# A change to a kernel

A Trainium2 kernel in raw Bass. Each change is traced through the code before it is run; then its result is given, and at the end why.

## The inputs

From the reference program:

~~~python
kernel_name = 'mk_dlrm_tower_d1_rec_r8_011a5e'
~~~

The reference program's inputs, by name, type and shape:

~~~text
r_dense_output: float32 [2048, 128]
ids: int32 [2048, 26]
tbl_0: float32 [1000, 128]
tbl_1: float32 [1250, 128]
tbl_2: float32 [12500, 128]
tbl_3: float32 [1250, 128]
tbl_4: float32 [125000, 128]
tbl_5: float32 [1250, 128]
tbl_6: float32 [12500, 128]
tbl_7: float32 [1000, 128]
tbl_8: float32 [1000, 128]
tbl_9: float32 [1250, 128]
tbl_10: float32 [1000, 128]
tbl_11: float32 [12500, 128]
tbl_12: float32 [1250, 128]
tbl_13: float32 [12500, 128]
tbl_14: float32 [1000, 128]
tbl_15: float32 [1250, 128]
tbl_16: float32 [12500, 128]
tbl_17: float32 [1000, 128]
tbl_18: float32 [1000, 128]
tbl_19: float32 [1000, 128]
tbl_20: float32 [12500, 128]
tbl_21: float32 [1250, 128]
tbl_22: float32 [1000, 128]
tbl_23: float32 [1000, 128]
tbl_24: float32 [1250, 128]
tbl_25: float32 [1000, 128]
W_top1: float32 [607, 512]
b_top1: float32 [512]
W_top2: float32 [512, 256]
b_top2: float32 [256]
W_top3: float32 [256, 1]
~~~

## The kernel

This version passes the check below. Lines that stand in the diff are not repeated here, as marked.

~~~python
from contextlib import ExitStack
# ... lines 2 to 9 stand in the diff
P = 128
# ... lines 11 to 17 stand in the diff
K_MAX = (F - 1) // 2
PAIRS = F * (F - 1) // 2
ZC = 3
# ... lines 21 to 36 stand in the diff
SKIPPED = 2
BANKS = 2
def group_turn(i, u, g):
    if isinstance(i, int) and i == 0:
        return SKIPPED + u * NG + g
    return i * (2 * TURNS) + (u * TURNS + (g + 1 if g else 0))
def pairs_turn(i, u, last=False):
    return i * (2 * TURNS) + (2 * TURNS + u if last else (u + 2) * TURNS + 1)
def turn_bank(u, g, first):
    return group_turn(0, u, g) % BANKS if first else (u * TURNS + (g + 1 if g else 0)) % BANKS
def pairs_bank(u, last):
    return pairs_turn(0, u, last) % BANKS
def pair_rows():
    first = {}
    n = D
    for a in range(F):
        for b in range(a + 1, F):
            first[a, b] = n
            n += 1
    rows = []
    for k in range(1, K_MAX + 1):
        for f in range(F):
# ... lines 59 to 75 stand in the diff
        def psum(name, shape):
            return ctx.enter_context(nc.psum_tensor(name, shape, F32))
# ... lines 78 to 99 stand in the diff
        z = sb("z", [P, 2, F + K_MAX, SUB], F32)
# ... lines 101 to 108 stand in the diff
        mlp_ps = psum("mlp_ps", [P, 512])[:, 0:N]
        ids_in = [sem(f"ids_in{u}") for u in range(2)]
        rows_in = [[sem(f"rows_in{u}_{g}") for g in range(NG)] for u in range(2)]
        ids_b_in = sem("ids_b_in")
        staged_in = sem("staged_in")
        zt_in = sem("zt_in")
        table_in = [sem(f"table_in{o}") for o in range(NS)]
        w1z_in = sem("w1z_in")
        w1ab_in = sem("w1ab_in")
        mlp_in = sem("mlp_in")
        y_out = sem("y_out")
        pool_passed = sem("pool_passed")
        sp_passed = sem("sp_passed")
        ident_zero = sem("ident_zero")
        ident_done = sem("ident_done")
        row_i_done = sem("row_i_done")
# ... lines 125 to 132 stand in the diff
        ids_s_done = sem("ids_s_done")
        onehot_done = sem("onehot_done")
        picked = sem("picked")
        pick_taken = sem("pick_taken")
        grammed = sem("grammed")
# ... lines 138 to 146 stand in the diff
            def load_ids(i, u):
                sp.dma_start(idx[:, u, :], ids_fetched[bass.ds(i * N + u * P, P), :])\
                    .then_inc(ids_in[u], 16)
            def load_ids_b(i):
                sp.dma_start(ids_b[:, :, :], ids_selected[:, bass.ds(i * N, N)]
                             .rearrange("(a t) n -> a t n", a=1).to_broadcast([CR, NS, N]))\
                    .then_inc(ids_b_in, 16)
            def load_dense(i):
# ... lines 155 to 176 stand in the diff
                sp.sem_inc(sp_passed, 1)
                load_ids(i + 1, u)
            def next_dense(i):
                sp.wait_ge(staged_taken, i * 2 + 2)
                sp.sem_inc(sp_passed, 1)
                load_dense(i + 1)
            def next_ids_b(i):
                sp.wait_ge(ids_s_done, i + 2)
                sp.sem_inc(sp_passed, 1)
                load_ids_b(i + 2)
            def pair(i):
# ... lines 188 to 194 stand in the diff
            next_dense(0)
            next_ids(0, 1)
            next_ids_b(0)
            with sp.Fori(1, NP - 2) as i:
# ... lines 199 to 208 stand in the diff
            pool.memset(ident[:, :], 0.0).then_inc(ident_zero, 1)
# ... lines 210 to 216 stand in the diff
                    pool.wait_ge(ids_in[u], i * 16 + 16)
                    pool.sem_inc(pool_passed, 1)
                    for g, (a, b) in enumerate(GROUPS):
                        pool.wait_ge(turned, i * (2 * TURNS) + (u * TURNS + g + SKIPPED + 1))
                        pool.sem_inc(pool_passed, 1)
                        for s in range(a, b):
                            n = s - S0
                            pool.indirect_dma_start(
                                rows[:, u, n, :], None, tables[FETCHED[n]],
                                bass.IndirectOffsetOnAxis(ap=idx[:, u, n:n + 1], axis=0))\
                                .then_inc(rows_in[u][g], 16)
        @block.tensor
        def _(pe):
            def turn_rows(i, u, g, first=False):
                a, b = GROUPS[g]
                bank = turn_bank(u, g, first)
                pe.wait_ge(rows_in[u][g], i * (16 * (b - a)) + 16 * (b - a))
                pe.wait_ge(turn_taken, group_turn(i, u, g) + 1)
                for s in range(a, b):
                    t = pe.transpose(turn_ps[:, bank, (s - a) * P:(s - a + 1) * P],
                                     rows[:, u, s - S0, :], ident[:, :])
                t.then_inc(turned, 1)
            def gram_blocks(i, u, c):
                if c == 0:
                    pe.wait_ge(turn_taken, group_turn(i, u, NG - 1) + (BANKS + 1))
                    pe.wait_ge(staged_taken, i * 2 + (u + 1))
# ... lines 243 to 251 stand in the diff
            def turn_pairs(i, u, last=False):
                pe.wait_ge(pairs_done, i * 2 + (u + 1))
                pe.wait_ge(turn_taken, pairs_turn(i, u, last) + 1)
                flat = pairs[:, u, :, :].rearrange("p k f -> p (k f)")
                for c in range(ZC):
                    t = pe.transpose(turn_ps[0:ZK, pairs_bank(u, last), c * P:(c + 1) * P],
                                     flat[:, c * ZK:(c + 1) * ZK], ident[:, :])
                t.then_inc(turned, 1)
            def pick(i, o):
                pe.wait_ge(onehot_done, i * NS + (o + 1))
                pe.wait_ge(pick_taken, i * NS + (o + 1))
# ... lines 263 to 357 stand in the diff
                dve.tensor_copy(feat[:, u, :, 0:S0].rearrange("d p s -> d s p"),
                                staged[:, :, u * P:(u + 1) * P]).then_inc(staged_taken, 1)
            def place_rows(i, u, g, first=False):
                a, b = GROUPS[g]
                dve.wait_ge(turned, group_turn(i, u, g) + (rows_free + 1))
                dve.tensor_copy(feat[:, u, :, a:b].rearrange("d p s -> d s p"),
                                turn_ps[:, turn_bank(u, g, first), 0:(b - a) * P]
                                .rearrange("d (s p) -> d s p", p=P)).then_inc(turn_taken, 1)
            def make_z(i, u):
                dve.wait_ge(gram_taken, i * (2 * GRAMS) + ((u + 1) * GRAMS + 2))
                dve.transpose(z[:, u, 0:F, :], gram[:, u, :, :])
                dve.transpose(z[:, u, F:F + K_MAX, :], gram[:, u, 0:K_MAX, :]).then_inc(z_done, 1)
                dve.wait_ge(z_done, i * 2 + (u + 3))
                flat = z[:, u, :, :].rearrange("p g f -> p (g f)")
                diagonals = bass.AP(flat.tensor, flat.offset + SUB,
                                    [list(flat.ap[0]), [SUB, K_MAX], [SUB + 1, F]])
                dve.tensor_copy(pairs[:, u, :, :], diagonals).then_inc(pairs_done, 1)
            def place_pairs(i, u, last=False):
                dve.wait_ge(turned, pairs_turn(i, u, last) + (rows_free + 1))
                dve.tensor_copy(zt[0:ZK, 0:ZC, u * P:(u + 1) * P].rearrange("k c (j s) -> k c s j", s=QUADS),
                                turn_ps[0:ZK, pairs_bank(u, last), 0:ZC * P]
# ... lines 379 to 434 stand in the diff
                if c == 0:
                    act.wait_ge(z_done, i * 2 + (u + 1))
# ... lines 437 to 499 stand in the diff
    from concourse.bass_utils import run_bass_kernel_spmd as run
    a = {k: np.asarray(v) for k, v in inputs.items()}
    ids, w1 = a["ids"], a["W_top1"]
    arrays = {
        "dense_t": a["r_dense_output"].T,
        "ids_fetched": ids[:, FETCHED],
        "ids_selected": ids[:, SELECTED].T,
# ... lines 507 to 515 stand in the diff
    nc = bacc.Bacc("TRN2", target_bir_lowering=False, num_devices=1)
    ap = {k: nc.dram_tensor(k, v.shape, mybir.dt.from_np(v.dtype), kind="ExternalInput").ap()
          for k, v in arrays.items()}
    out = nc.dram_tensor("y_out_dram", (ids.shape[0], 1), F32, kind="ExternalOutput").ap()
    tower(nc, ap["dense_t"], ap["ids_fetched"], ap["ids_selected"],
          [ap[f"tbl_{f}"] for f in range(len(TABLE_ROWS))], ap["w1_pairs"], ap["w1_dense"],
          ap["w2"], ap["w3"], ap["b1"], ap["b2"], out)
    return run(nc, [arrays], core_ids=[0]).results[0]["y_out_dram"]
~~~

## The check

Each version is built for the chip and then run in the instruction-level simulator with its race detector on. The run must end, and the outputs must be finite and agree with the reference within bounds. A version can fail by a data race, a semaphore race, a deadlock, NaN or inf, wrong values, a read of memory that it has not written, or a refusal by the build. The simulator fills memory that was never written with NaN and refuses most reads of bytes that still belong to an earlier tile. The race detector takes semaphore waits and drains, with what follows from them, as order. Queue order serves between TensorE's matmuls and transposes, except in the row-tile case below; on another engine it does not order a compute instruction's write after an earlier compute instruction's read, whatever the distance. It also counts as data races, when nothing orders them, two engines on one PSUM bank and 32-partition quadrant, reads included; two matmuls from different row tiles of one tiling mode into one bank and quadrant; and two Pool instructions in which different Q7 cores both read or both write the same 16 partitions, the cores being counted from each operand's start partition. A wait on an engine's compute instruction covers its earlier compute instructions. Most reads of SBUF or PSUM bytes last written under another tensor's name are refused, padding included.

## Change 1, to the kernel above

~~~diff
--- before.py
+++ after.py
@@ -2,8 +2,9 @@
 import concourse.bass as bass
 from concourse import mybir
 F32 = mybir.dt.float32
-BF16 = mybir.dt.bfloat16
-I16 = mybir.dt.int16
+F32R = mybir.dt.float32r
+U32 = mybir.dt.uint32
+F16 = mybir.dt.float16
 I32 = mybir.dt.int32
 ALU = mybir.AluOpType
 ACT = mybir.ActivationFunctionType
@@ -11,7 +12,7 @@
 D = 128
 TABLE_ROWS = [1000, 1250, 12500, 1250, 125000, 1250, 12500, 1000, 1000, 1250, 1000, 12500, 1250,
               12500, 1000, 1250, 12500, 1000, 1000, 1000, 12500, 1250, 1000, 1000, 1250, 1000]
-SELECTED = [0, 7, 8, 10, 14]
+SELECTED = [0, 7, 8, 10, 14, 17, 18]
 FETCHED = [f for f in range(len(TABLE_ROWS)) if f not in SELECTED]
 SLOTS = [0] + [1 + f for f in SELECTED] + [1 + f for f in FETCHED]
 F = len(SLOTS)
@@ -21,16 +22,21 @@
 ZK = PAIRS // ZC
 SUB = 32
 QUADS = P // SUB
+GM = P - SUB + F
 ROWS = 1000
 CHUNKS = 8
 CR = ROWS // CHUNKS
-PARTS = 3
+PARTS = 2
+LEADING = 0xFFFFF000
+STAGES = 4
+RING = 3
 NS = len(SELECTED)
 NF = len(FETCHED)
 S0 = 1 + NS
-GROUP = 4
-GROUPS = [(s, min(s + GROUP, F)) for s in range(S0, F, GROUP)]
+GROUP_SIZES = [4, 4, 4, 4, 2, 1]
+GROUPS = [(S0 + sum(GROUP_SIZES[:g]), S0 + sum(GROUP_SIZES[:g + 1])) for g in range(len(GROUP_SIZES))]
 NG = len(GROUPS)
+assert GROUPS[-1][1] == F
 GRAMS = 4
 GB = SUB // GRAMS
 TURNS = NG + 1
@@ -59,17 +65,15 @@
             a, b = SLOTS[f], SLOTS[(f + k) % F]
             rows.append(first[min(a, b), max(a, b)])
     return rows
-def part_order():
-    return [(q, k - q) for k in range(NS + PARTS - 1) for q in range(PARTS) if 0 <= k - q < NS]
 def tower(nc, dense_t, ids_fetched, ids_selected, tables, w1_pairs, w1_dense, w2, w3, b1, b2, out):
     B = dense_t.shape[1]
     H1 = w1_dense.shape[2]
     H2 = w2.shape[1]
-    C1, C2 = H1 // P, H2 // P
+    C1 = H1 // P
     N = 2 * P
     NP = B // N
-    MLPS = C1 + C2 + 1
-    assert (C1, C2, GRAMS) == (4, 2, 4) and NS <= GRAMS + 1 and NG > GRAMS
+    ROW = CHUNKS * D
+    assert (C1, GRAMS, NG, NS) == (4, 4, 6, 7)
     with ExitStack() as ctx:
         def sb(name, shape, dt):
             return ctx.enter_context(nc.sbuf_tensor(name, shape, dt))
@@ -78,22 +82,21 @@
         def sem(name):
             return ctx.enter_context(nc.semaphore(name))
         ident = sb("ident", [P, P], F32)
-        row_i = sb("row_i", [CR, CHUNKS], I32)
-        row_id = sb("row_id", [CR, CHUNKS], F32)
+        row_i = sb("row_i", [CR, 1], I32)
+        row_id = sb("row_id", [CR, 1], F32)
         w1z = sb("w1z", [ZK, ZC, H1], F32)
         w1ab = sb("w1ab", [P, 2, H1], F32)
         w1d = sb("w1d", [P, H1], F32)
         w2s = sb("w2s", [P, C1, H2], F32)
-        w3s = sb("w3s", [P, C2], F32)
         b1s = sb("b1s", [P, C1], F32)
-        b2s = sb("b2s", [P, C2], F32)
-        rest = sb("rest", [CR, NS, CHUNKS * D], F32)
-        parts = sb("parts", [CR, NS, PARTS, CHUNKS * D], BF16)
+        w3s = sb("w3s", [P, H2], F32)
+        b2s = sb("b2s", [P, H2], F32)
+        parts = sb("parts", [CR, NS, PARTS, ROW], F32R)
         idx = sb("idx", [P, 2, NF], I32)
         rows = sb("rows", [P, 2, NF, D], F32)
         ids_b = sb("ids_b", [CR, NS, N], I32)
-        ids_s = sb("ids_s", [CR, NS, N], I16)
-        onehot = sb("onehot", [CR, NS, CHUNKS, N], BF16)
+        ids_s = sb("ids_s", [CR, NS, N], F16)
+        onehot = sb("onehot", [CR, RING, CHUNKS, N], F32R)
         staged = sb("staged", [P, S0, N], F32)
         feat = sb("feat", [P, 2, P, SUB], F32)
         gram = sb("gram", [P, 2, F, SUB], F32)
@@ -101,8 +104,14 @@
         pairs = sb("pairs", [P, 2, K_MAX, F], F32)
         zt = sb("zt", [P, ZC + 1, N], F32)
         h1 = sb("h1", [P, C1, N], F32)
-        h2 = sb("h2", [P, C2, N], F32)
-        y = sb("y", [1, B], F32)
+        h2 = sb("h2", [P, 2, H2], F32)
+        h2w = sb("h2w", [P, 2, H2], F32)
+        y = sb("y", [P, B // P], F32)
+        yt = sb("yt", [B // P, P], F32)
+        staging = feat[0:CR, 1, :, :].rearrange("p s f -> p (s f)")
+        tables_s = [staging[:, k * ROW:(k + 1) * ROW] for k in range(STAGES)]
+        leading = [z[0:CR, :, :, :].rearrange("p u g f -> p (u g f)")[:, k * ROW:(k + 1) * ROW]
+                   for k in range(2)]
         turn_ps = psum("turn_ps", [P, 2, 512])
         gram_ps = psum("gram_ps", [P, 2, GB * P])
         pick_ps = psum("pick_ps", [P, 512])[:, 0:N]
@@ -125,8 +134,9 @@
         row_id_done = sem("row_id_done")
         feat_zero = sem("feat_zero")
         w1d_done = sem("w1d_done")
-        act_part = sem("act_part")
-        dve_rest = sem("dve_rest")
+        leading_done = sem("leading_done")
+        high_done = sem("high_done")
+        low_done = sem("low_done")
         turned = sem("turned")
         turn_taken = sem("turn_taken")
         staged_taken = sem("staged_taken")
@@ -138,9 +148,16 @@
         gram_taken = sem("gram_taken")
         z_done = sem("z_done")
         pairs_done = sem("pairs_done")
-        layer = sem("layer")
-        layer_taken = sem("layer_taken")
+        hidden = sem("hidden")
+        hidden_taken = sem("hidden_taken")
+        second = sem("second")
+        second_taken = sem("second_taken")
+        scored = sem("scored")
+        y_turned = sem("y_turned")
+        yt_done = sem("yt_done")
         rows_free = TURNS * 2
+        def columns(half):
+            return slice(0, N) if half is None else slice(half * P, (half + 1) * P)
         block = ctx.enter_context(nc.Block())
         @block.sync
         def _(sp):
@@ -155,22 +172,29 @@
                 sp.dma_start(staged[:, 0, :], dense_t[:, bass.ds(i * N, N)]).then_inc(staged_in, 16)
             def load_zt(i):
                 sp.dma_start(zt[:, ZC, :], dense_t[:, bass.ds(i * N, N)]).then_inc(zt_in, 16)
-            for u in range(2):
-                load_ids(0, u)
-            for o in range(NS):
-                sp.dma_start(rest[:, o, :], tables[SELECTED[o]].rearrange("(r c) d -> r (c d)", c=CHUNKS))\
+            load_ids(0, 0)
+            load_ids_b(0)
+            def load_table(o):
+                sp.dma_start(tables_s[o % STAGES], tables[SELECTED[o]].rearrange("(r c) d -> r (c d)", c=CHUNKS))\
                     .then_inc(table_in[o], 16)
-            load_ids_b(0)
+            for o in range(STAGES):
+                load_table(o)
+                if o == 0:
+                    load_ids(0, 1)
             load_dense(0)
             load_zt(0)
-            sp.dma_start(w1z[:, :, :], w1_pairs.rearrange("(c k) n -> k c n", c=ZC)).then_inc(w1z_in, 16)
-            sp.dma_start(w1ab[:, :, :], w1_dense.rearrange("a k n -> k a n")).then_inc(w1ab_in, 16)
-            sp.dma_start(w2s[:, :, :], w2.rearrange("(c k) n -> k c n", c=C1)).then_inc(mlp_in, 16)
-            sp.dma_start(w3s[:, :], w3).then_inc(mlp_in, 16)
-            sp.dma_start(b1s[:, :], b1).then_inc(mlp_in, 16)
-            sp.dma_start(b2s[:, :], b2).then_inc(mlp_in, 16)
+            for o in range(STAGES, NS):
+                sp.wait_ge(low_done, o - STAGES + 1)
+                load_table(o)
             sp.wait_ge(ids_s_done, 1)
             load_ids_b(1)
+            sp.wait_ge(rows_in[0][NG // 2], 16 * (GROUPS[NG // 2][1] - GROUPS[NG // 2][0]))
+            sp.dma_start(w1ab[:, :, :], w1_dense.rearrange("a k n -> k a n")).then_inc(w1ab_in, 16)
+            sp.dma_start(w1z[:, :, :], w1_pairs.rearrange("(c k) n -> k c n", c=ZC)).then_inc(w1z_in, 16)
+            sp.dma_start(w2s[:, :, :], w2.rearrange("(c k) n -> k c n", c=C1)).then_inc(mlp_in, 16)
+            sp.dma_start(w3s[:, :], w3.to_broadcast([P, H2])).then_inc(mlp_in, 16)
+            sp.dma_start(b1s[:, :], b1).then_inc(mlp_in, 16)
+            sp.dma_start(b2s[:, :], b2.to_broadcast([P, H2])).then_inc(mlp_in, 16)
             last_group = 16 * (GROUPS[-1][1] - GROUPS[-1][0])
             def next_ids(i, u):
                 sp.wait_ge(rows_in[u][NG - 1], i * last_group + last_group)
@@ -188,7 +212,7 @@
                 next_ids(i, 0)
                 next_dense(i)
                 next_ids(i, 1)
-                sp.wait_ge(layer, i * MLPS - (MLPS - C1))
+                sp.wait_ge(hidden, i * C1)
                 sp.sem_inc(sp_passed, 1)
                 load_zt(i)
             next_ids(0, 0)
@@ -199,10 +223,10 @@
                 pair(i)
                 next_ids_b(i)
             pair(NP - 2)
-            sp.wait_ge(layer, (NP - 2) * MLPS + C1)
+            sp.wait_ge(hidden, (NP - 1) * C1)
             load_zt(NP - 1)
-            sp.wait_ge(layer_taken, NP * MLPS + 1)
-            sp.dma_start(out.rearrange("b a -> a b"), y[:, :]).then_inc(y_out, 16)
+            sp.wait_ge(yt_done, 1)
+            sp.dma_start(out.rearrange("(t p) a -> t (p a)", p=P), yt[:, :]).then_inc(y_out, 16)
             sp.wait_ge(y_out, 16)
         @block.gpsimd
         def _(pool):
@@ -210,7 +234,7 @@
             pool.wait_ge(ident_zero, 1)
             pool.affine_select(out=ident[:, :], in_=ident[:, :], compare_op=ALU.not_equal, fill=1.0,
                                base=0, pattern=[[-1, P]], channel_multiplier=1).then_inc(ident_done, 1)
-            pool.iota(row_i[:, :], pattern=[[1, CHUNKS]], base=0, channel_multiplier=CHUNKS)\
+            pool.iota(row_i[:, :], pattern=[[0, 1]], base=0, channel_multiplier=CHUNKS)\
                 .then_inc(row_i_done, 1)
             with pool.Fori(0, NP) as i:
                 for u in range(2):
@@ -243,9 +267,9 @@
                 pe.wait_ge(gram_taken, i * (2 * GRAMS) + (u * GRAMS + c + 1))
                 for k in range(GB):
                     j = c * GB + k
-                    m = pe.matmul(gram_ps[:, c % 2, k * P:k * P + QUADS * F]
+                    m = pe.matmul(gram_ps[0:GM, c % 2, k * P:k * P + QUADS * F]
                                   .rearrange("p (s g) -> p s g", s=QUADS),
-                                  feat[:, u, j * QUADS:(j + 1) * QUADS, :].rearrange("d s f -> d (s f)"),
+                                  feat[:, u, j * QUADS:(j + 1) * QUADS, :].rearrange("d s f -> d (s f)")[:, 0:GM],
                                   feat[:, u, j * QUADS:(j + 1) * QUADS, 0:F],
                                   start=True, stop=True)
                 m.then_inc(grammed, 1)
@@ -263,95 +287,170 @@
                 for c in range(CHUNKS):
                     for q in range(PARTS):
                         m = pe.matmul(pick_ps, parts[:, o, q, c * D:(c + 1) * D],
-                                      onehot[:, o, c, :], start=(c == 0 and q == 0),
+                                      onehot[:, o % RING, c, :], start=(c == 0 and q == 0),
                                       stop=(c == CHUNKS - 1 and q == PARTS - 1))
                 m.then_inc(picked, 1)
-            def mlp(i, n, last=False):
-                pe.wait_ge(layer_taken, i * MLPS + (n + 1))
+            def layer1(i, n, ps=mlp_ps, half=None, last=False):
+                x = columns(half)
                 if n == 0:
-                    pe.wait_ge(turn_taken, pairs_turn(i, 1, last) + (BANKS + 1))
+                    pe.wait_ge(turn_taken, pairs_turn(i, 0 if half == 0 else 1, last) + (BANKS + 1))
                     pe.wait_ge(zt_in, i * 16 + 16)
-                if n < C1:
-                    for c in range(ZC):
-                        pe.matmul(mlp_ps, w1z[:, c, n * P:(n + 1) * P], zt[0:ZK, c, :],
-                                  start=(c == 0), stop=False)
-                    h = pe.matmul(mlp_ps, w1d[:, n * P:(n + 1) * P], zt[:, ZC, :],
-                                  start=False, stop=True)
-                elif n < C1 + C2:
-                    m = n - C1
-                    for c in range(C1):
-                        h = pe.matmul(mlp_ps, w2s[:, c, m * P:(m + 1) * P], h1[:, c, :],
-                                      start=(c == 0), stop=(c == C1 - 1))
+                for c in range(ZC):
+                    pe.matmul(ps[:, x], w1z[:, c, n * P:(n + 1) * P], zt[0:ZK, c, x],
+                              start=(c == 0), stop=False)
+                pe.matmul(ps[:, x], w1d[:, n * P:(n + 1) * P], zt[:, ZC, x],
+                          start=False, stop=True).then_inc(hidden, 1)
+            def layer1_in_turn(i, n):
+                if n == 0:
+                    pe.wait_ge(second_taken, i * 2 + 1)
                 else:
-                    for c in range(C2):
-                        h = pe.matmul(mlp_ps[0:1, :], w3s[:, c:c + 1], h2[:, c, :],
-                                      start=(c == 0), stop=(c == C2 - 1))
-                h.then_inc(layer, 1)
+                    pe.wait_ge(hidden_taken, i * C1 + n)
+                layer1(i, n)
+            def layer2(i, u, ps=mlp_ps):
+                for c in range(C1):
+                    m = pe.matmul(ps, h1[:, c, u * P:(u + 1) * P], w2s[:, c, :],
+                                  start=(c == 0), stop=(c == C1 - 1))
+                m.then_inc(second, 1)
+            def layer2_in_turn(i, u):
+                if u == 0:
+                    pe.wait_ge(hidden_taken, i * C1 + C1)
+                else:
+                    pe.wait_ge(second_taken, i * 2 + 2)
+                layer2(i, u)
             pe.sem_inc(turned, rows_free + SKIPPED)
             pe.wait_ge(ident_done, 1)
-            order = part_order()
-            for k in range(max(NS, NG)):
-                if k < NG:
-                    turn_rows(0, 0, k, first=True)
-                if k < NS:
-                    pe.wait_ge(act_part, order.index((PARTS - 1, k)) + 1)
-                    pick(0, k)
+            for o in range(NS):
+                if o < NG:
+                    turn_rows(0, 0, o, first=True)
+                pe.wait_ge(high_done, o + 1)
+                pe.wait_ge(low_done, o + 1)
+                pick(0, o)
+            def pair(i, first=False):
+                gram_blocks(i, 0, 0)
+                turn_rows(i, 1, 0, first)
+                gram_blocks(i, 0, 1)
+                if not first:
+                    turn_pairs(i - 1, 1)
+                turn_rows(i, 1, 1, first)
+                gram_blocks(i, 0, 2)
+                if not first:
+                    layer1_in_turn(i - 1, 0)
+                turn_rows(i, 1, 2, first)
+                gram_blocks(i, 0, 3)
+                if not first:
+                    layer1_in_turn(i - 1, 1)
+                turn_rows(i, 1, 3, first)
+                pick(i + 1, 0)
+                if not first:
+                    layer1_in_turn(i - 1, 2)
+                turn_rows(i, 1, 4, first)
+                pick(i + 1, 1)
+                turn_rows(i, 1, 5, first)
+                if not first:
+                    layer1_in_turn(i - 1, 3)
+                gram_blocks(i, 1, 0)
+                pick(i + 1, 2)
+                turn_rows(i + 1, 0, 0)
+                gram_blocks(i, 1, 1)
+                turn_pairs(i, 0)
+                pick(i + 1, 3)
+                turn_rows(i + 1, 0, 1)
+                gram_blocks(i, 1, 2)
+                pick(i + 1, 4)
+                if not first:
+                    layer2_in_turn(i - 1, 0)
+                turn_rows(i + 1, 0, 2)
+                gram_blocks(i, 1, 3)
+                turn_rows(i + 1, 0, 3)
+                pick(i + 1, 5)
+                turn_rows(i + 1, 0, 4)
+                pick(i + 1, 6)
+                turn_rows(i + 1, 0, 5)
+                if not first:
+                    layer2_in_turn(i - 1, 1)
+            pair(0, first=True)
             pe.wait_ge(w1z_in, 16)
             pe.wait_ge(w1d_done, 1)
             pe.wait_ge(mlp_in, 64)
-            def pair(i, first=False, last=False):
-                for c in range(GRAMS):
-                    gram_blocks(i, 0, c)
-                    if c == 1 and not first:
-                        turn_pairs(i - 1, 1)
-                    if c > 1 and not first:
-                        mlp(i - 1, c - 2)
-                    turn_rows(i, 1, c, first)
-                if not last:
-                    pick(i + 1, 0)
-                if not first:
-                    mlp(i - 1, 2)
-                for g in range(GRAMS, NG):
-                    turn_rows(i, 1, g, first)
-                if not first:
-                    mlp(i - 1, 3)
-                for c in range(GRAMS):
-                    gram_blocks(i, 1, c)
-                    if c == 1:
-                        turn_pairs(i, 0, last)
-                    if not last and c + 1 < NS:
-                        pick(i + 1, c + 1)
-                    if c == 2 and not first:
-                        mlp(i - 1, C1)
-                    if not last:
-                        turn_rows(i + 1, 0, c)
-                if not first:
-                    mlp(i - 1, C1 + 1)
-                if not last:
-                    for g in range(GRAMS, NG):
-                        turn_rows(i + 1, 0, g)
-                if not first:
-                    mlp(i - 1, C1 + 2)
-            pair(0, first=True)
             with pe.Fori(1, NP - 1) as i:
                 pair(i)
-            pair(NP - 1, last=True)
-            turn_pairs(NP - 1, 1, last=True)
-            for n in range(MLPS):
-                mlp(NP - 1, n, last=True)
+            i = NP - 1
+            gram_blocks(i, 0, 0)
+            turn_rows(i, 1, 0)
+            gram_blocks(i, 0, 1)
+            turn_pairs(i - 1, 1)
+            turn_rows(i, 1, 1)
+            gram_blocks(i, 0, 2)
+            pe.wait_ge(second_taken, (i - 1) * 2 + 1)
+            layer1(i - 1, 0)
+            turn_rows(i, 1, 2)
+            gram_blocks(i, 0, 3)
+            pe.wait_ge(pick_taken, NP * NS + 1)
+            layer1(i - 1, 1, ps=pick_ps)
+            turn_rows(i, 1, 3)
+            pe.wait_ge(hidden_taken, (i - 1) * C1 + 1)
+            layer1(i - 1, 2)
+            turn_rows(i, 1, 4)
+            pe.wait_ge(hidden_taken, (i - 1) * C1 + 2)
+            layer1(i - 1, 3, ps=pick_ps)
+            pe.wait_ge(hidden_taken, (i - 1) * C1 + C1)
+            layer2(i - 1, 0)
+            layer2(i - 1, 1, ps=pick_ps)
+            turn_rows(i, 1, 5)
+            gram_blocks(i, 1, 0)
+            gram_blocks(i, 1, 1)
+            turn_pairs(i, 0, last=True)
+            gram_blocks(i, 1, 2)
+            gram_blocks(i, 1, 3)
+            pe.wait_ge(second_taken, i * 2)
+            layer1(i, 0, half=0, last=True)
+            pe.wait_ge(second_taken, i * 2 + 1)
+            layer1(i, 1, ps=pick_ps, half=0)
+            pe.wait_ge(hidden_taken, i * C1 + 1)
+            layer1(i, 2, half=0)
+            pe.wait_ge(hidden_taken, i * C1 + 2)
+            layer1(i, 3, ps=pick_ps, half=0)
+            turn_pairs(i, 1, last=True)
+            pe.wait_ge(hidden_taken, i * C1 + C1)
+            layer2(i, 0)
+            layer1(i, 0, ps=pick_ps, half=1, last=True)
+            pe.wait_ge(second_taken, i * 2 + 2)
+            layer1(i, 1, half=1)
+            pe.wait_ge(hidden_taken, (i + 1) * C1 + 1)
+            layer1(i, 2, ps=pick_ps, half=1)
+            pe.wait_ge(hidden_taken, (i + 1) * C1 + 2)
+            layer1(i, 3, half=1)
+            pe.wait_ge(hidden_taken, (i + 1) * C1 + C1)
+            layer2(i, 1, ps=pick_ps)
+            pe.wait_ge(scored, NP * 2)
+            pe.transpose(mlp_ps[0:B // P, 0:P], y[:, :], ident[:, :]).then_inc(y_turned, 1)
         @block.vector
         def _(dve):
             def convert_ids(i):
                 dve.wait_ge(ids_b_in, i * 16 + 16)
-                dve.tensor_copy(ids_s[:, :, :], ids_b[:, :, :]).then_inc(ids_s_done, 1)
+                dve.tensor_scalar(ids_s[:, :, :], ids_b[:, :, :], row_id[:, 0:1], None, ALU.subtract)\
+                    .then_inc(ids_s_done, 1)
             def make_onehot(i, o, first=False):
                 dve.wait_ge(ids_s_done, i + 1)
-                if not first:
-                    dve.wait_ge(picked, i * NS - (NS - o - 1))
+                if o >= RING:
+                    dve.wait_ge(picked, i * NS + (o - RING + 1))
+                elif not first:
+                    before = max(k for k in range(NS) if k % RING == o)
+                    dve.wait_ge(picked, i * NS - (NS - before - 1))
                 for c in range(CHUNKS):
-                    t = dve.tensor_scalar(onehot[:, o, c, :], ids_s[:, o, :], row_id[:, c:c + 1],
+                    t = dve.tensor_scalar(onehot[:, o % RING, c, :], ids_s[:, o, :], float(c),
                                           None, ALU.is_equal)
                 t.then_inc(onehot_done, 1)
+            def make_parts(o):
+                dve.wait_ge(table_in[o], 16)
+                if o >= 2:
+                    dve.wait_ge(high_done, o - 1)
+                dve.tensor_scalar(leading[o % 2].bitcast(U32), tables_s[o % STAGES].bitcast(U32),
+                                  LEADING, None, ALU.bitwise_and).then_inc(leading_done, 1)
+                make_onehot(0, o, first=True)
+                dve.wait_ge(leading_done, o + 1)
+                dve.tensor_tensor(parts[:, o, 1, :], tables_s[o % STAGES], leading[o % 2], ALU.subtract)\
+                    .then_inc(low_done, 1)
             def place_staged(i, u):
                 dve.wait_ge(pick_taken, i * NS + (NS + 1))
                 dve.wait_ge(staged_in, i * 16 + 16)
@@ -379,56 +478,83 @@
                                 .rearrange("k (c s j) -> k c s j", c=ZC, s=QUADS))\
                     .then_inc(turn_taken, 1)
             dve.sem_inc(turn_taken, BANKS + SKIPPED)
-            dve.sem_inc(z_done, 2)
             for u in range(2):
-                dve.memset(feat[:, u, :, F:SUB], 0.0).then_inc(feat_zero, 1)
+                dve.memset(gram[:, u, :, :], 0.0).then_inc(z_done, 1)
+            dve.memset(feat[:, 0, :, F:SUB], 0.0).then_inc(feat_zero, 1)
             dve.wait_ge(row_i_done, 1)
             dve.tensor_copy(row_id[:, :], row_i[:, :]).then_inc(row_id_done, 1)
             dve.wait_ge(row_id_done, 1)
             convert_ids(0)
-            for n, (q, o) in enumerate(part_order()):
-                if q == 0:
-                    make_onehot(0, o, first=True)
-                if q < PARTS - 1:
-                    dve.wait_ge(act_part, n + 1)
-                    dve.tensor_tensor(rest[:, o, :], rest[:, o, :], parts[:, o, q, :], ALU.subtract)\
-                        .then_inc(dve_rest, 1)
-            for g in range(NG):
-                place_rows(0, 0, g, first=True)
+            for o in range(NS):
+                make_parts(o)
+                if 1 <= o <= NG:
+                    place_rows(0, 0, o - 1, first=True)
             place_staged(0, 0)
-            dve.wait_ge(w1ab_in, 16)
-            dve.tensor_tensor(w1d[:, :], w1ab[:, 0, :], w1ab[:, 1, :], ALU.add).then_inc(w1d_done, 1)
-            def pair(i, first=False, last=False):
+            dve.memset(feat[:, 1, :, F:SUB], 0.0).then_inc(feat_zero, 1)
+            def score(i, u, ps=mlp_ps):
+                dve.wait_ge(second, i * 2 + (u + 1))
+                dve.tensor_tensor(h2[:, u, :], ps, b2s[:, :], ALU.add).then_inc(second_taken, 1)
+                dve.wait_ge(second_taken, i * 2 + (u + 2))
+                dve.scalar_tensor_tensor(h2w[:, u, :], h2[:, u, :], 0.0, w3s[:, :], ALU.max, ALU.mult,
+                                         accum_out=y[:, bass.ds(i * 2 + u, 1)]).then_inc(scored, 1)
+            def pair(i, first=False):
                 place_staged(i, 1)
-                if not last:
-                    convert_ids(i + 1)
-                for c in range(GRAMS):
-                    if c == 1 and not first:
-                        place_pairs(i - 1, 1)
-                    place_rows(i, 1, c, first)
-                    if not last and c < min(NS, GRAMS - 1):
-                        make_onehot(i + 1, c)
+                convert_ids(i + 1)
+                place_rows(i, 1, 0, first)
+                make_onehot(i + 1, 0)
+                if not first:
+                    place_pairs(i - 1, 1)
+                place_rows(i, 1, 1, first)
+                make_onehot(i + 1, 1)
+                place_rows(i, 1, 2, first)
+                make_onehot(i + 1, 2)
+                place_rows(i, 1, 3, first)
                 make_z(i, 0)
-                for g in range(GRAMS, NG):
-                    place_rows(i, 1, g, first)
-                if not last:
-                    for o in range(GRAMS - 1, NS):
-                        make_onehot(i + 1, o)
-                for c in range(GRAMS):
-                    if c == 1:
-                        place_pairs(i, 0, last)
-                    if not last:
-                        place_rows(i + 1, 0, c)
-                if not last:
-                    place_staged(i + 1, 0)
-                    for g in range(GRAMS, NG):
-                        place_rows(i + 1, 0, g)
+                place_rows(i, 1, 4, first)
+                place_rows(i, 1, 5, first)
+                make_onehot(i + 1, 3)
+                if first:
+                    dve.wait_ge(w1ab_in, 16)
+                    dve.tensor_tensor(w1d[:, :], w1ab[:, 0, :], w1ab[:, 1, :], ALU.add).then_inc(w1d_done, 1)
+                place_rows(i + 1, 0, 0)
+                make_onehot(i + 1, 4)
+                place_pairs(i, 0)
+                place_rows(i + 1, 0, 1)
+                make_onehot(i + 1, 5)
+                place_rows(i + 1, 0, 2)
+                if not first:
+                    score(i - 1, 0)
+                make_onehot(i + 1, 6)
+                place_rows(i + 1, 0, 3)
+                place_rows(i + 1, 0, 4)
+                place_rows(i + 1, 0, 5)
+                place_staged(i + 1, 0)
                 make_z(i, 1)
+                if not first:
+                    score(i - 1, 1)
+            dve.sem_inc(second_taken, 1)
             pair(0, first=True)
+            dve.wait_ge(mlp_in, 64)
             with dve.Fori(1, NP - 1) as i:
                 pair(i)
-            pair(NP - 1, last=True)
-            place_pairs(NP - 1, 1, last=True)
+            i = NP - 1
+            place_staged(i, 1)
+            place_rows(i, 1, 0)
+            place_pairs(i - 1, 1)
+            for g in range(1, 4):
+                place_rows(i, 1, g)
+            make_z(i, 0)
+            place_rows(i, 1, 4)
+            score(i - 1, 0)
+            score(i - 1, 1, ps=pick_ps)
+            place_rows(i, 1, 5)
+            place_pairs(i, 0, last=True)
+            make_z(i, 1)
+            place_pairs(i, 1, last=True)
+            score(i, 0)
+            score(i, 1, ps=pick_ps)
+            dve.wait_ge(y_turned, 1)
+            dve.tensor_copy(yt[:, :], mlp_ps[0:B // P, 0:P]).then_inc(yt_done, 1)
         @block.scalar
         def _(act):
             def keep_grams(i, u, c):
@@ -437,63 +563,68 @@
                 act.wait_ge(grammed, i * (2 * GRAMS) + (u * GRAMS + c + 1))
                 blocks = gram_ps[:, c % 2, :].rearrange("p (j x) -> p j x", j=GB)
                 for s in range(QUADS):
-                    q = slice(s * SUB, (s + 1) * SUB)
+                    q = slice(s * SUB, s * SUB + F)
                     t = act.activation(gram[q, u, :, c * GB:(c + 1) * GB].rearrange("p g j -> p j g"),
                                        blocks[q, :, s * F:(s + 1) * F], ACT.Copy)
                 t.then_inc(gram_taken, 1)
             def keep_pick(i, o):
                 act.wait_ge(picked, i * NS + (o + 1))
                 act.activation(staged[:, 1 + o, :], pick_ps, ACT.Copy).then_inc(pick_taken, 1)
-            def keep_mlp(i, n):
-                act.wait_ge(layer, i * MLPS + (n + 1))
-                if n < C1:
-                    t = act.activation(h1[:, n, :], mlp_ps, ACT.Relu, bias=b1s[:, n:n + 1])
-                elif n < C1 + C2:
-                    m = n - C1
-                    t = act.activation(h2[:, m, :], mlp_ps, ACT.Relu, bias=b2s[:, m:m + 1])
-                else:
-                    t = act.activation(y[:, bass.ds(i * N, N)], mlp_ps[0:1, :], ACT.Copy)
-                t.then_inc(layer_taken, 1)
+            def keep_hidden(i, n, ps=mlp_ps, half=None):
+                x = columns(half)
+                act.wait_ge(hidden, i * C1 + (n + 1 + (C1 if half == 1 else 0)))
+                act.activation(h1[:, n, x], ps[:, x], ACT.Relu, bias=b1s[:, n:n + 1]).then_inc(hidden_taken, 1)
             act.sem_inc(gram_taken, 2)
             act.sem_inc(pick_taken, 1)
-            act.sem_inc(layer_taken, 1)
-            order = part_order()
-            taken_off = [x for x in order if x[0] < PARTS - 1]
-            for q, o in order:
-                if q == 0:
-                    act.wait_ge(table_in[o], 16)
-                else:
-                    act.wait_ge(dve_rest, taken_off.index((q - 1, o)) + 1)
-                act.activation(parts[:, o, q, :], rest[:, o, :], ACT.Copy).then_inc(act_part, 1)
+            for o in range(NS):
+                act.wait_ge(leading_done, o + 1)
+                act.activation(parts[:, o, 0, :], leading[o % 2], ACT.Copy).then_inc(high_done, 1)
+                if o > 0:
+                    keep_pick(0, o - 1)
+            keep_pick(0, NS - 1)
+            def pair(i, first=False):
+                keep_grams(i, 0, 0)
+                keep_grams(i, 0, 1)
+                keep_grams(i, 0, 2)
+                if not first:
+                    keep_hidden(i - 1, 0)
+                keep_grams(i, 0, 3)
+                if not first:
+                    keep_hidden(i - 1, 1)
+                act.wait_ge(staged_taken, i * 2 + 2)
+                keep_pick(i + 1, 0)
+                if not first:
+                    keep_hidden(i - 1, 2)
+                keep_pick(i + 1, 1)
+                if not first:
+                    keep_hidden(i - 1, 3)
+                keep_grams(i, 1, 0)
+                keep_pick(i + 1, 2)
+                keep_grams(i, 1, 1)
+                keep_pick(i + 1, 3)
+                keep_grams(i, 1, 2)
+                keep_pick(i + 1, 4)
+                keep_grams(i, 1, 3)
+                keep_pick(i + 1, 5)
+                keep_pick(i + 1, 6)
+            pair(0, first=True)
             act.wait_ge(mlp_in, 64)
-            for o in range(NS):
-                keep_pick(0, o)
-            def pair(i, first=False, last=False):
-                for c in range(GRAMS):
-                    keep_grams(i, 0, c)
-                    if c > 1 and not first:
-                        keep_mlp(i - 1, c - 2)
-                if not last:
-                    act.wait_ge(staged_taken, i * 2 + 2)
-                    keep_pick(i + 1, 0)
-                if not first:
-                    keep_mlp(i - 1, 2)
-                    keep_mlp(i - 1, 3)
-                for c in range(GRAMS):
-                    keep_grams(i, 1, c)
-                    if not last and c + 1 < NS:
-                        keep_pick(i + 1, c + 1)
-                    if c == 2 and not first:
-                        keep_mlp(i - 1, C1)
-                if not first:
-                    keep_mlp(i - 1, C1 + 1)
-                    keep_mlp(i - 1, C1 + 2)
-            pair(0, first=True)
             with act.Fori(1, NP - 1) as i:
                 pair(i)
-            pair(NP - 1, last=True)
-            for n in range(MLPS):
-                keep_mlp(NP - 1, n)
+            i = NP - 1
+            keep_grams(i, 0, 0)
+            keep_grams(i, 0, 1)
+            keep_grams(i, 0, 2)
+            keep_hidden(i - 1, 0)
+            keep_grams(i, 0, 3)
+            keep_hidden(i - 1, 1, ps=pick_ps)
+            keep_hidden(i - 1, 2)
+            keep_hidden(i - 1, 3, ps=pick_ps)
+            for c in range(GRAMS):
+                keep_grams(i, 1, c)
+            for half in range(2):
+                for n in range(C1):
+                    keep_hidden(i, n, ps=pick_ps if (n + half) % 2 else mlp_ps, half=half)
 def kernel(**inputs):
     import numpy as np
     import concourse.bacc as bacc
@@ -507,9 +638,9 @@
         "w1_pairs": w1[pair_rows()],
         "w1_dense": np.stack([w1[:D], w1[D + PAIRS:]]),
         "w2": a["W_top2"],
-        "w3": a["W_top3"].reshape(-1, P).T,
+        "w3": a["W_top3"].reshape(1, -1),
         "b1": a["b_top1"].reshape(-1, P).T,
-        "b2": a["b_top2"].reshape(-1, P).T,
+        "b2": a["b_top2"].reshape(1, -1),
     }
     arrays |= {f"tbl_{f}": a[f"tbl_{f}"] for f in range(len(TABLE_ROWS))}
     arrays = {k: np.ascontiguousarray(v) for k, v in arrays.items()}
~~~

### Trace

1. Hunks in order.
- Constants: SELECTED has 7 tables, groups are 4,4,4,4,2,1, and PARTS=2, STAGES=4, RING=3, GM=123 are set.
- Buffers: `rest` is gone. `parts` and `onehot` become F32R, `ids_s` F16. `h2w` and `yt` are new. `tables_s` is a view of `feat[:,1]`, `leading` a view of `z`.
- Semaphores: `leading_done`, `high_done`, `low_done`, `hidden`, `second` and their partners replace the old ones.
- SP: tables staged through a ring of 4, weights later, new output store.
- Pool: iota of one column.
- PE: gram M=123, onehot ring, layer 2 with batch on partitions, unrolled tail using `pick_ps`.
- DVE: masked split, gram memset, `score`, new order.
- ACT: high parts, `keep_hidden`, new order.
- Host: w3 and b2 as rows.

2. Shapes. NF=19, S0=8, F=27, and the sizes sum to 19, so the assert holds. K_MAX=13, ZK=117. `feat[:,1]` holds 128*32=4096 words, which is 4 tables of 1024. `z` holds 2*40*32=2560 words and `leading` needs 2048. Tables 17 and 18 have 1000 rows, which is 125*8.

3. Space, with H2=256. The large items are parts 57344, feat 32768, onehot 24576, rows 19456, z 10240, staged 8192, ids_b 7168, gram 6912, w1z 6144. With the rest the total is about 205 thousand bytes against about 212,800, more than 5 KiB free. PSUM is 2+4+1+1 = 8 banks.

4. One-hot values. `ids_s` = id - 8p lies in -992..999, exact in fp16. Comparing with `float(c)` selects row 8p+c, as the table layout `(r c)` has it. The mask 0xFFFFF000 keeps the sign, the exponent and 11 fraction bits. The low remainder has at most 12 significant bits. Both parts and the one-hot are F32R, so the operand types agree. In raw-bit mode an immediate is a raw 32-bit pattern (the Trainium skill, "DVE: scalar operands, raw-bit mode, write accounting and state across instructions").

5. Can `leading[o % 2]` be overwritten early? ACT's read two tables back is closed by `dve.wait_ge(high_done, o - 1)`. DVE's own subtract of o-2 also read it, and queue order does not serve. But `make_parts(o-1)` waits `leading_done` >= o, on an instruction issued after that subtract, which covers it. The staging slot is closed by `sp.wait_ge(low_done, o - STAGES + 1)`: load 4 waits for 1, load 6 for 3.

6. When does `feat[:,1]` become feature memory? Its padding memset follows `place_staged(0, 0)`, which waits `pick_taken` >= 8. That is the initial 1 plus 7 picks, and each pick waited `low_done`, so all staging reads are ordered before it. `feat_zero` has no waiter. For u=1, `gram_blocks` waits `staged_taken` >= 2, a later DVE instruction than the memset. All columns are rewritten: 0:8, 8:27 and 27:32. `z` is first rewritten in `make_z(0,0)` after `gram_taken` >= 6, behind all of ACT's high copies.

7. Gram padding. ACT now writes 27 of each 32 partitions, while DVE transposes all 32. The others come from `dve.memset(gram[:, u, :, :], 0.0)`. ACT waits `z_done` >= 1 and >= 2 before its first writes, and DVE then waits on ACT, so the memset is ordered before the read too. PSUM rows 123:128 are neither written nor read, since q ends at 96+27.

8. One-hot ring. Slot reuse for o>=3 waits `picked` >= 7i+o-2, which is pick o-3. For o=0,1,2 the former users are 6,4,5, giving 7i, 7i-2, 7i-1, each exact. At start `make_onehot(0,3)` needs pick 0, which needs only table 0's parts and `turn_rows(0,0,0)` with 3 <= 4. `turn_rows(0,0,2)` needs 5, from `place_rows(0,0,0)` after `make_parts(1)`. Pick 1 needs `keep_pick(0,0)`, which follows ACT's copy of table 1. No cycle arises.

9. Turn numbering. First turns are 2..7 and 8..13, then (1,0,0)=14, pairs(0,0)=15, (1,0,1)=16 and up to (1,0,5)=20, (1,1,0)=21, pairs(0,1)=22. PE and DVE follow this order, and banks alternate by parity. In the tail, pairs are 14i+14 and 14i+15. Pool's wait for (i+1,1,5) is 14i+29, met by turn (i+1,0,0), whose rows are gathered earlier.

10. Middle trip, possible cycles. PE layer1(i-1,1) needs KH0, which follows gram copy 2, issued before it. Pick 1 needs keep_pick 0, which needs `place_staged(i,1)`. G(1,0) needs `place_rows(i,1,5)`, behind `make_z(i,0)`, which needs gram copy 3 only. Pick 6 needs one-hot 6, behind `score(i-1,0)`, whose `layer2(i-1,0)` PE issues before. Layer2(i-1,1) needs that score. Each need points backwards.

11. Feature reuse. `place_staged(i+1,0)` waits for pick(i+1,6), issued by PE after gram_blocks(i,0,3). `place_staged(i,1)` waits for pick(i,6), after gram_blocks(i-1,1,3). `convert_ids(i+1)` follows `place_staged(i,1)`, so every one-hot of i has been read into a pick.

12. MLP and scores. `mlp_ps` goes to layer1(i,0) after `second_taken` >= 2i+1, initial 1 plus 2i scores. `h2` is rewritten by a score two later, and the intervening score's `second_taken` wait covers the old read. `b2s` and `w3s` are behind `dve.wait_ge(mlp_in, 64)`. `zt` halves are rewritten only behind turn_pairs, issued after the previous layer1 readers, and the dense slot behind `hidden` >= 4i.

13. Tail, i=NP-1. `pick_ps` is free at `pick_taken` >= 7NP+1. Layers alternate mlp, pick, mlp, pick, with waits +1 and +2. Half 0 begins at `second_taken` >= 2i (score(i-1,0) done), then 2i+1 for `pick_ps`. Half 1 starts in `pick_ps` after all four were taken, and `mlp_ps` returns at 2i+2. ACT's `(n + half) % 2` picks the same banks. No bank has two engines in it. The final transpose waits `scored` >= 2NP, and `yt` stores t rows of 128 batch values, matching `(t p)`.

14. SP. The wait on `rows_in[0][3]` >= 64 depends only on initial gathers. `w1ab` then arrives for DVE in pair 0, and `ids_b` for pair 1 is loaded before it. `load_zt(1)` needs `hidden` >= 4, from layer1(0), which uses the initial load. No cycle.

15. Nothing found fails. The riskiest new access is the padding memset over DVE's own staging reads in `feat[:,1]`, closed by `place_staged`'s `pick_taken` wait through `low_done`. What doubt remains is the builder's handling of F32R and the 32-bit mask immediate. The forecast is a pass.

Verdict before the run: it passes the check (chance of passing: 84 in 100).

### Result

The version passed the check.

## Why change 1 passed

A near version failed with a data race:

~~~text
RaceCondition: Single-core race (core 0)
WRITE(h2) without proper synchronization with prior op READ(h2) which is DVE instruction #672, but this WRITE is only synchronized with DVE instructions through #671.
Prior Instruction I-1939 : DVE TensorScalarPtr wait:S[second_taken]>=14 out=[dt.float32@h2w_set:[[256, 128], [1, 256]], dt.float32@y_set+12:[[16, 128], [1, 1]]] in=[dt.float32@h2_set:[[256, 128], [1, 256]], 0, dt.float32@w3s_set:[[256, 128], [1, 256]]] op0=AluOpType.max reverse0=False op1=AluOpType.mult reverse1=False apply_transpose=False is_tensor_scalar_addr=False is_scalar_tensor_tensor=True is_tensor_tensor_scan=False negate_second_output=False  update:S[scored]++1
[cut]
~~~

From that version to this one:

~~~diff
--- before.py
+++ after.py
@@ -105,6 +105,6 @@
         zt = sb("zt", [P, ZC + 1, N], F32)
         h1 = sb("h1", [P, C1, N], F32)
-        h2 = sb("h2", [P, H2], F32)
-        h2w = sb("h2w", [P, H2], F32)
+        h2 = sb("h2", [P, 2, H2], F32)
+        h2w = sb("h2w", [P, 2, H2], F32)
         y = sb("y", [P, B // P], F32)
         yt = sb("yt", [B // P, P], F32)
@@ -494,7 +494,7 @@
             def score(i, u, ps=mlp_ps):
                 dve.wait_ge(second, i * 2 + (u + 1))
-                dve.tensor_tensor(h2[:, :], ps, b2s[:, :], ALU.add).then_inc(second_taken, 1)
+                dve.tensor_tensor(h2[:, u, :], ps, b2s[:, :], ALU.add).then_inc(second_taken, 1)
                 dve.wait_ge(second_taken, i * 2 + (u + 2))
-                dve.scalar_tensor_tensor(h2w[:, :], h2[:, :], 0.0, w3s[:, :], ALU.max, ALU.mult,
+                dve.scalar_tensor_tensor(h2w[:, u, :], h2[:, u, :], 0.0, w3s[:, :], ALU.max, ALU.mult,
                                          accum_out=y[:, bass.ds(i * 2 + u, 1)]).then_inc(scored, 1)
             def pair(i, first=False):
~~~

The easiest place to break is DVE's reuse of `h2`. In `score`, the second instruction reads `h2`, and the only own wait before it, `second_taken`, covers the first. The rule comes from the check: on DVE, queue order does not place a write after an earlier read.

The near version had one `h2`. Its message shows the read, DVE #672, waiting `second_taken`>=14 and writing `y_set+12`. From `i * 2 + (u + 2)`, that is score index 12, or i=6, u=0. B//P is 16, so NP=8 and this is the tail's `score(i-1, 0)`. The message does not print the writer. It is likely the `tensor_tensor` of the adjacent `score(i-1, 1, ps=pick_ps)`. Its wait on `second` adds nothing later, since PE issues `layer2(i - 1, 1, ps=pick_ps)` right after `layer2(i - 1, 0)` with no wait on `second_taken` between them. What covers #671 is DVE's own wait for `second_taken`>=14, which stands before #672 and so does not cover #672 itself. That fits "only synchronized with DVE instructions through #671".

With `h2[:, u, :]`, score n writes the half that score n-2 read. Score n-1 has already waited for `second_taken` on its own `tensor_tensor`, issued after that read, so the read is covered. The same wait orders the reuse of `h2w[:, u, :]`. In the loop, `make_z`'s `z_done` wait lies between the two scores. The tail has nothing between them.

On a chip. No chip run of this version is shown, and a pass in the simulator leaves that open.

The trace in hindsight. The forecast was right. Step 12 decided it: "the intervening score's `second_taken` wait covers the old read". It did not single out the adjacent tail scores. Step 15 ranked the padding memset as riskiest instead.

Two steps overstate an "only", harmlessly. Step 8 says pick 0 "needs only table 0's parts and `turn_rows(0,0,0)`", but `pick` also waits `onehot_done` >= 1 and `pick_taken` >= 1. Step 10 says `make_z(i,0)` "needs gram copy 3 only", but it also waits `z_done` on its own transpose.

The pass settles, for the build and the simulator, the open doubt about F32R and the mask immediate.

To carry over. When a DVE scratch tile is rewritten by the next call of a helper, check that some wait covers the helper's last read, above all where an unrolled tail puts two calls side by side. A wait on the helper's first instruction does not cover its second; two alternating halves let the next call's wait do so.
